# A change to a kernel

A Trainium2 kernel in raw Bass. Each change is traced through the code before it is run; then its result is given, and at the end why.

## The inputs

From the reference program:

~~~python
kernel_name = 'mk_xattn_ffn_d1_seqx_r8_068f8f'
~~~

The reference program's inputs, by name, type and shape:

~~~text
x: float32 [8, 128, 512]
ctx_4096: float32 [8, 128, 512]
L0_xattn_Wq: float32 [512, 4096]
L0_xattn_Wk: float32 [512, 512]
L0_xattn_Wv: float32 [512, 512]
L0_xattn_Wo: float32 [4096, 512]
L0_ffn_w_gate: float32 [1376, 512]
L0_ffn_w_up: float32 [1376, 512]
L0_ffn_w_down: float32 [512, 1376]
~~~

## The kernel

This version passes the check below. Parts that the changes do not touch are left out, as marked.

~~~python
from contextlib import ExitStack
import concourse.bass as bass
from concourse import mybir
F32 = mybir.dt.float32
F16 = mybir.dt.float16
I32 = mybir.dt.int32
ALU = mybir.AluOpType
ACT = mybir.ActivationFunctionType
AX = mybir.AxisListType
P = 128
B, T, H = 8, 128, 512
TOK = B * T
HC = H // P
NG, GH, D = 4, 8, 128
FF = 1376
FT = -(-FF // P)
BLK = 32
QUADS = 16
UNITS = 3 * FT
X_SCALE = 2.0 ** 6
W_SCALE = 2.0 ** 10
QKV_SCALE = 2.0 ** 6
P_SCALE = 2.0 ** 12
PROJ_OUT = QKV_SCALE / (X_SCALE * W_SCALE)
HEAD_OUT = QKV_SCALE / (P_SCALE * QKV_SCALE)
WO_OUT = 1.0 / (QKV_SCALE * W_SCALE)
SCORE = float(D) ** -0.5 / QKV_SCALE ** 2
QMAX = 65535.0
ROUND1 = 1.5 * 2.0 ** 23
SIG_STEPS = 65536.0
WMAX = 7.0
KB = 256
AHEAD = 2
Q_AHEAD = 6
STEPS = NG * QUADS
LATE = STEPS - Q_AHEAD
CAP = QMAX + 0.5 - 2.0 ** -6
SIG_TOP = 11.090339630053647
P_FIRST = 8
OQ_PIECES = [(0, 0, 2), (0, 2, 5), (0, 5, FT)] + [(b, *span) for b in range(1, B) for span in ((0, 5), (5, FT))]
X2_AT = {60: (0, 1), 61: (2, 3), 62: (4, 5), 63: (6,)}
EARLY = 4
SLOT_OF = (5, 9, 13, 25)
WO_AT = (1, 2, 3, 4, 5, 6, 13, 14)
WQ_AT = (7, 8, 8, 9, 10, 10, 11, 11)
def units_at(t, stage):
    n = t - stage
    return (EARLY + n // 2,) if n >= 0 and n % 2 == 0 and EARLY + n // 2 < UNITS else ()
def units_in(slot, stage):
    return tuple(v for v, s in enumerate(SLOT_OF) if s + stage == slot)
def wo_at(t):
    g, k = t // QUADS, t % QUADS
    return tuple((g + 1) * GH + j for j in range(GH) if WO_AT[j] == k and g < NG - 1)
def wq_at(t):
    g, k = t // QUADS, t % QUADS
    return tuple((g + 1) * GH + j for j in range(GH) if WQ_AT[j] == k and g < NG - 1)
def build(nc, x, ctx_t, wq, wk, wv, wo, w_units, w_ready, out):
    stack = ExitStack()
    with stack:
        arena = stack.enter_context(nc.sbuf_tensor("arena", [P, 204 * KB], F32))
        def f32(kb, n):
            return arena[:, kb * KB:kb * KB + n]
        def f16(kb, n):
            return arena[:, kb * KB:kb * KB + n // 2].bitcast(F16)
        def small(name, shape, dt=F32):
            return stack.enter_context(nc.sbuf_tensor(name, shape, dt))
        def sem(name):
            return stack.enter_context(nc.semaphore(name))
# ... lines 69 to 88 left out
        wgu = f16(16, 2 * FT * 1024).rearrange("p (u r n) -> p u r n", u=2 * FT, r=2)
        xln2 = f32(112, 4096).rearrange("p (b h) -> p b h", b=B)
        x2t = f32(80, 4096).rearrange("p (c t) -> p c t", c=HC)
        xq = f16(0, 8192).rearrange("p (r c t) -> p r c t", r=2, c=HC)
        up = f32(60, FT * TOK).rearrange("p (t n) -> p t n", t=FT)
        gate = f32(104, FT * TOK).rearrange("p (t n) -> p t n", t=FT)
# ... lines 95 to 98 left out
        x2t_i, up_i, gate_i, sig_i = (a.bitcast(I32) for a in (x2t, up, gate, sig))
# ... lines 100 to 110 left out
        amax = small("amax", [P, 2, 16])
        wscale = small("wscale", [P, 2, 16])
        winv = small("winv", [P, 2, 16])
        stats = small("stats", [P, 5, 2, 2 * FT + 1])
        x_worst = small("x_worst", [P, 4])
        top = small("top", [P, 4])
        spare = small("spare", [P, 1])
        top_i = top[:, :].bitcast(I32)
        y_ext = small("y_ext", [P, B, 2])
        worst = small("worst", [P, 2])
        worst_all = small("worst_all", [P, 2])
        qc = small("qc", [P, 5, 12])
        QX, QG, QU, QP, QO = range(5)
        psum = stack.enter_context(nc.psum_tensor("bank", [P, 8, 512], F32))
        banks = [psum[:, i, :] for i in range(8)]
        SC, OB, YB, QB, WB = 0, 4, 5, 6, 7
        def UP_BANK(n):
            return (4 + n) % 8
        ctx_loaded = [sem(f"ctx_loaded{c}") for c in range(HC + 1)]
        wk_loaded = [sem(f"wk_loaded{c}") for c in range(HC)]
        wv_loaded, x_loaded = sem("wv_loaded"), sem("x_loaded")
        wq_loaded = [sem("wq_loaded0"), sem("wq_loaded1")]
        wo_loaded = [sem("wo_loaded0"), sem("wo_loaded1")]
        f_loaded, w_stored = sem("f_loaded"), [sem("w_stored0"), sem("w_stored1")]
        wg_loaded, wu_loaded, wd_loaded = sem("wg_loaded"), sem("wu_loaded"), sem("wd_loaded")
        stored = sem("stored")
        ident_set, mhalf_set, stats_set, warm_set = sem("ident_set"), sem("mhalf_set"), sem("stats_set"), sem("warm_set")
        src_hi, src_lo = sem("src_hi"), sem("src_lo")
        wk_hi, wk_lo, wv_hi, wv_lo = sem("wk_hi"), sem("wk_lo"), sem("wv_hi"), sem("wv_lo")
        kv_mm, kv_hi, kv_free = sem("kv_mm"), sem("kv_hi"), sem("kv_free")
        xt_mm, xt_hi, xt_free = sem("xt_mm"), sem("xt_hi"), sem("xt_free")
        ln_stat, ln_mv = sem("ln_stat"), sem("ln_mv")
        ln_var, ln_rstd, ln_out = sem("ln_var"), sem("ln_rstd"), sem("ln_out")
        wq_hi, wq_lo, wo_hi, wo_lo = sem("wq_hi"), sem("wq_lo"), sem("wo_hi"), sem("wo_lo")
        nraw_out = sem("nraw_out")
        sc_mm, max_out, exp_out, rsum_out, norm_out = (sem(n) for n in ("sc_mm", "max_out", "exp_out", "rsum_out", "norm_out"))
        p_hi, p_lo, pt_loaded = sem("p_hi"), sem("p_lo"), [sem("pt_loaded0"), sem("pt_loaded1")]
        pv_mm, o_hi, o_lo = sem("pv_mm"), sem("o_hi"), sem("o_lo")
        wo_mm, y_add = sem("wo_mm"), sem("y_add")
        q_mm, q_hi, q_lo = sem("q_mm"), sem("q_hi"), sem("q_lo")
        amax_out, wscale_fl, wscale_out, w_norm, w_clip, w_round, w_dq, w_hi, w_lo = (
            sem(n) for n in ("amax_out", "wscale_fl", "wscale_out", "w_norm", "w_clip", "w_round", "w_dq", "w_hi", "w_lo"))
        ln2_stat, ln2_mv, ln2_var, ln2_rstd, ln2_out = (sem(n) for n in ("ln2_stat", "ln2_mv", "ln2_var", "ln2_rstd", "ln2_out"))
        x2_mm, x2_copied, y_ext_out, x2_stat = sem("x2_mm"), sem("x2_copied"), sem("y_ext_out"), sem("x2_stat")
        o_stat = sem("o_stat")
        ones_set = sem("ones_set")
        x_turned, x_top, x_diag, x_spread = (sem(n) for n in ("x_turned", "x_top", "x_diag", "x_spread"))
        worst_out, worst_red, q_inv, dve_chain = (sem(n) for n in ("worst_out", "worst_red", "q_inv", "dve_chain"))
        xq_round, xq_hi, xq_lo = (sem(n) for n in ("xq_round", "xq_hi", "xq_lo"))
        g_mm, g_free, u_mm, u_free = sem("g_mm"), sem("g_free"), sem("u_mm"), sem("u_free")
        g_round, g_arg, sig_out, sig_round, gs_out = (sem(n) for n in ("g_round", "g_arg", "sig_out", "sig_round", "gs_out"))
        top_round, top_arg, top_step, top_out = (sem(n) for n in ("top_round", "top_arg", "top_step", "top_out"))
        p_round, u_round, o_prod = sem("p_round"), sem("u_round"), sem("o_prod")
        oq_round, oq_hi, oq_lo = sem("oq_round"), sem("oq_hi"), sem("oq_lo")
        d_mm, y_ready = sem("d_mm"), sem("y_ready")
        wq_d = wq.rearrange("(c p) n -> p c n", p=P)
        wk_d = wk.rearrange("(c p) n -> p c n", p=P)
        wv_d = wv.rearrange("(c p) n -> p c n", p=P)
        ctx_d = ctx_t.rearrange("(c p) t -> p c t", p=P)
        x_d = x.rearrange("b t h -> t b h")
        out_d = out.rearrange("b t h -> t b h")
        units_d = w_units.rearrange("u p n -> p u n")
        ready_d = w_ready.rearrange("u p n -> p u n")
        block = stack.enter_context(nc.Block())
        @block.sync
        def _(sp):
            for c in range(HC):
                sp.dma_start(wkv_raw[:, 0, c], wk_d[:, c]).then_inc(wk_loaded[c], 16)
                sp.dma_start(ctx_raw[:, c, 0:512], ctx_d[:, c, 0:512]).then_inc(ctx_loaded[c], 16)
            sp.dma_start(ctx_raw[:, :, 512:TOK], ctx_d[:, :, 512:TOK]).then_inc(ctx_loaded[HC], 16)
            sp.dma_start(wkv_raw[:, 1], wv_d).then_inc(wv_loaded, 16)
            sp.dma_start(y, x_d).then_inc(x_loaded, 16)
            def load_wq(n):
                if n >= 2:
                    sp.wait_ge(wq_lo, n - 1)
                sp.dma_start(wq_raw[:, n % 2], wq_d[:, :, n * D:(n + 1) * D]).then_inc(wq_loaded[n % 2], 16)
            def load_wo(n):
                if n >= 2:
                    sp.wait_ge(wo_lo, n - 1)
                sp.dma_start(wo_raw[:, n % 2], wo[n * D:(n + 1) * D, :]).then_inc(wo_loaded[n % 2], 16)
            def load_unit(v):
                if v >= 1:
                    sp.wait_ge(w_norm, v)
                sp.dma_start(f_raw, units_d[:, v, :]).then_inc(f_loaded, 16)
            def store_unit(v):
                sp.wait_ge(w_lo, v + 1)
                sp.dma_start(ready_d[:, v, :], f_out[:, v % 2].rearrange("p r n -> p (r n)")).then_inc(w_stored[v % 2], 16)
            def turn_p(t):
                sp.wait_ge(p_lo, t + 1)
                sp.dma_start_transpose(pt_s[:, t % 2].rearrange("p r c (h t) -> p (r c h) t", h=4),
                                       p_16[:, t % 2].rearrange("p r n -> p (r n)")).then_inc(pt_loaded[t % 2], 16)
            def load_turned(dst, u, loaded):
                sp.dma_start_transpose(dst.rearrange("p r (c n) -> p (r c) n", n=P), w_ready[u]).then_inc(loaded, 16)
# ... lines 204 to 253 left out
        def _(pe):
            def three(bank, a, b, chunks, start=True, stop=True):
                last = None
                for c in range(chunks):
                    for n, (i, j) in enumerate(((0, 0), (0, 1), (1, 0))):
                        last = nc.tensor.matmul(bank, a(i, c), b(j, c), start=start and c == 0 and n == 0,
                                                stop=stop and c == chunks - 1 and n == 2)
                return last
            def k_tile(slot, n, half, g):
                pe.wait_ge(kv_free, n)
                three(banks[g][:, :], lambda r, c: wkv_s[:, 0, r, c, g * D:(g + 1) * D],
                      lambda r, c: src_t[:, slot, r, c, half * 512:(half + 1) * 512], HC).then_inc(kv_mm, 1)
            def v_tile(slot, n, tile, j):
                pe.wait_ge(kv_free, n)
                three(banks[j][:, :], lambda r, c: src_t[:, slot, r, c, tile * P:(tile + 1) * P],
                      lambda r, c: wkv_s[:, 1, r, c, :], HC).then_inc(kv_mm, 1)
            def transpose_x(b):
                pe.wait_ge(ln_out, b + 1)
                pe.wait_ge(xt_free, b + 1)
                for c in range(HC):
                    mm = nc.tensor.transpose(banks[4 + b % 4][:, c * P:(c + 1) * P], xln[:, b, c * P:(c + 1) * P], ident[:, :])
                mm.then_inc(xt_mm, 1)
            def keep_warm(n):
                for _ in range(n):
                    nc.tensor.matmul(banks[OB][:, :], warm[:, 0:P], warm[:, :], start=True, stop=True)
# ... lines 279 to 305 left out
            def q_head(f, i):
                h, pair = 2 * (f % 4) + i, f % QUADS // 4
                return three(banks[QB + f % 2][:, i * 256:i * 256 + 256],
                             lambda r, c: wq_s[:, r, c, h * D:(h + 1) * D],
                             lambda r, c: src_t[:, 5, r, c, pair * 256:(pair + 1) * 256], HC)
            def q_first(f):
                if f % QUADS < 4:
                    pe.wait_ge(wq_lo, f // QUADS * GH + 2 * (f % QUADS) + 2)
                if f >= 2:
                    pe.wait_ge(q_lo, f - 1)
                q_head(f, 0)
            def q_second(f):
                q_head(f, 1).then_inc(q_mm, 1)
            def scores(t):
# ... lines 320 to 323 left out
                for j in range(2):
                    if t >= 2:
                        pe.wait_ge(exp_out, 4 * t - 6 + 2 * j)
                    for hh in (2 * j, 2 * j + 1):
                        h = hq * 4 + hh
                        o = banks[SC + 2 * (t % 2) + j][:, (hh % 2) * 256:(hh % 2) * 256 + 256].rearrange("p (u t) -> p u t", u=2)
                        for n, (i, r) in enumerate(((0, 0), (0, 1), (1, 0))):
                            mm = nc.tensor.matmul(o, q_s[:, buf, i, h, (b % 2) * P:(b % 2) * P + P],
                                                  kv5[:, g + 1, r, :, b * P:(b + 1) * P], start=n == 0, stop=n == 2)
                mm.then_inc(sc_mm, 1)
            def head_out(t):
                g, b = t // QUADS, t % QUADS // 2
                pe.wait_ge(pt_loaded[t % 2], 16 * (t // 2 + 1))
                for c in range(2):
                    for n, (i, r) in enumerate(((0, 0), (0, 1), (1, 0))):
                        mm = nc.tensor.matmul(banks[OB][:, :], kv[:, g + 1, 2 + i, (c * B + b) * P:(c * B + b + 1) * P],
                                              pt_s[:, t % 2, r, c, :], start=c == 0 and n == 0, stop=c == 1 and n == 2)
                mm.then_inc(pv_mm, 1)
            def project(t):
                par, hq = t // QUADS % 2, t % 2
# ... lines 344 to 353 left out
                for hh in range(4):
                    mm = nc.tensor.matmul(banks[YB][:, :], o_s[:, 1, hh * P:(hh + 1) * P], wo_s[:, par, 0, hq * 4 + hh, :],
                                          start=False, stop=hq == 1 and hh == 3)
                mm.then_inc(wo_mm, 1)
            def transpose_x2(b):
                pe.wait_ge(ln2_out, b + 1)
                if b >= 2:
                    pe.wait_ge(x2_copied, b - 1)
                for c in range(HC):
                    mm = nc.tensor.transpose(banks[QB + b % 2][:, c * P:(c + 1) * P], xln2[:, b, c * P:(c + 1) * P], ident[:, :])
                mm.then_inc(x2_mm, 1)
            pe.wait_ge(xt_free, 12)
            pe.wait_ge(kv_free, 28)
# ... lines 367 to 398 left out
            pe.wait_ge(worst_out, 1)
            nc.tensor.transpose(banks[SC][0:2, 0:P], worst[:, :], ident[:, :]).then_inc(x_turned, 1)
            pe.wait_ge(ones_set, 1)
            pe.wait_ge(x_diag, 1)
            nc.tensor.matmul(banks[SC + 1][:, 0:2], ones[0:2, :], x_worst[0:2, 1:3], start=True, stop=True).then_inc(x_spread, 1)
            keep_warm(12)
            def ffn_part(m, th, t, c, bank):
                for n, (i, j) in enumerate(((0, 0), (0, 1), (1, 0))):
                    mm = nc.tensor.matmul(banks[bank][:, :], wgu[:, m * FT + t, i, c * P:(c + 1) * P],
                                          xq[:, j, c, th * 512:(th + 1) * 512],
                                          start=c == 0 and n == 0, stop=c == HC - 1 and n == 2)
                return mm
            def gate_tiles(th, first):
                for t in range(first, FT):
                    pe.wait_ge(g_free, th * FT + t + 1)
                    for c in range(HC):
                        mm = ffn_part(0, th, t, c, t % 4)
                    mm.then_inc(g_mm, 1)
            pe.wait_ge(wg_loaded, 16 * FT)
            for c in range(HC):
                pe.wait_ge(xq_lo, c + 1)
                for t in range(3):
                    mm = ffn_part(0, 0, t, c, t)
                    if c == HC - 1:
                        mm.then_inc(g_mm, 1)
            for c in range(HC):
                mm = ffn_part(0, 0, 3, c, 3)
            mm.then_inc(g_mm, 1)
            gate_tiles(0, 4)
            pe.wait_ge(g_free, FT + 1)
            for c in range(HC):
                pe.wait_ge(xq_lo, HC + c + 1)
                mm = ffn_part(0, 1, 0, c, 0)
            mm.then_inc(g_mm, 1)
            gate_tiles(1, 1)
            pe.wait_ge(wu_loaded, 16 * FT)
            for n in range(2 * FT):
                if n == 4:
                    pe.wait_ge(g_free, 2 * FT + 3)
                if n >= 8:
                    pe.wait_ge(u_free, n - 7)
                for c in range(HC):
                    mm = ffn_part(1, n // FT, n % FT, c, UP_BANK(n))
                mm.then_inc(u_mm, 1)
            pe.wait_ge(u_free, 2 * FT)
            pe.wait_ge(worst_out, 5)
            keep_warm(16)
            pe.wait_ge(wd_loaded, 16 * FT)
            for b in range(B):
                if b >= 4:
                    pe.wait_ge(y_ready, b - 3)
                for t in range(FT):
                    for i, (batch, first, end) in enumerate(OQ_PIECES):
                        if batch == b and first == t:
                            pe.wait_ge(oq_lo, i + 1)
                    for m, (h, r) in enumerate(((0, 0), (0, 1), (1, 0))):
                        mm = nc.tensor.matmul(banks[b % 4][:, :], oq[:, h, t, b * P:(b + 1) * P], wd_s[:, t, r, :],
                                              start=t == 0 and m == 0, stop=t == FT - 1 and m == 2)
                mm.then_inc(d_mm, 1)
        @block.scalar
        def _(act):
            def hi(dst, src, scale):
                return nc.scalar.activation(dst, src, ACT.Copy, scale=scale)
            def wq_upper(n):
                act.wait_ge(wq_loaded[n % 2], 16 * (n // 2 + 1))
                hi(wq_s[:, 0, :, n % GH * D:(n % GH + 1) * D], wq_raw[:, n % 2], W_SCALE).then_inc(wq_hi, 1)
            def wo_upper(n):
                act.wait_ge(wo_loaded[n % 2], 16 * (n // 2 + 1))
                hi(wo_s[:, n // GH % 2, 0, n % GH, :], wo_raw[:, n % 2], W_SCALE).then_inc(wo_hi, 1)
            def unit_hi(v):
                act.wait_ge(w_dq, v + 1)
                if v >= 2:
                    act.wait_ge(w_stored[v % 2], 16 * (v // 2))
                hi(f_out[:, v % 2, 0], f_w[:, v % 2], W_SCALE).then_inc(w_hi, 1)
            def k_hi(n, src, half, g, bank):
                act.wait_ge(kv_mm, n)
                at = half * 512 + src * TOK
                hi(kv[:, 1 + g, 0, at:at + 512], banks[bank][:, :], PROJ_OUT).then_inc(kv_hi, 1)
            def v_hi(n, col, bank):
                act.wait_ge(kv_mm, n)
                hi(kv[:, 1:5, 2, col:col + P], banks[bank][:, :].rearrange("p (g d) -> p g d", g=NG), PROJ_OUT).then_inc(kv_hi, 1)
            def xt_upper(b):
                act.wait_ge(xt_mm, b + 1)
                hi(src_t[:, 5, 0, :, b * P:(b + 1) * P], banks[4 + b % 4][:, :].rearrange("p (c t) -> p c t", c=HC),
                   X_SCALE).then_inc(xt_hi, 1)
            def q_upper(f):
                act.wait_ge(q_mm, f + 1)
                head = 2 * (f % 4)
                hi(q_s[:, f // 4 % 2, 0, head:head + 2, :], banks[QB + f % 2][:, :].rearrange("p (h t) -> p h t", h=2),
                   PROJ_OUT).then_inc(q_hi, 1)
            def exps(t):
                if t >= 2:
                    act.wait_ge(p_lo, t - 1)
                act.wait_ge(max_out, t + 1)
                for hh in range(4):
                    bank = banks[SC + 2 * (t % 2) + hh // 2]
                    nc.scalar.activation(p_s[:, t % 2, :, hh, :],
                                         bank[:, (hh % 2) * 256:(hh % 2) * 256 + 256].rearrange("p (c t) -> p c t", c=2), ACT.Exp,
                                         bias=nmax[:, hh:hh + 1], scale=SCORE,
                                         accum_out=psums[:, t % 2, hh:hh + 1]).then_inc(exp_out, 1)
            def p_upper(t):
                act.wait_ge(norm_out, t + 1)
                hi(p_16[:, t % 2, 0, :], p_s[:, t % 2].rearrange("p c h t -> p (c h t)"), 1.0).then_inc(p_hi, 1)
            def copy_x2(b):
                act.wait_ge(x2_mm, b + 1)
                nc.scalar.activation(x2t[:, :, b * P:(b + 1) * P], banks[QB + b % 2][:, :].rearrange("p (c t) -> p c t", c=HC),
                                     ACT.Copy, scale=1.0).then_inc(x2_copied, 1)
# ... lines 506 to 510 left out
            act.wait_ge(ctx_loaded[HC], 16)
            hi(src_t[:, 0, 0, :, 512:TOK], ctx_raw[:, :, 512:TOK], X_SCALE).then_inc(src_hi, 1)
            act.wait_ge(wv_loaded, 16)
            hi(wkv_s[:, 1, 0], wkv_raw[:, 1], W_SCALE).then_inc(wv_hi, 1)
# ... lines 515 to 561 left out
            copy_x2(B - 1)
            def rounded(dst, src, q):
                return nc.scalar.activation(dst, src, ACT.Identity, scale=qc[:, q, 6:7], bias=qc[:, q, 7:8])
            def xq_half(i):
                act.wait_ge(xq_round, i + 1)
                hi(xq[:, 0, i % HC, (i // HC) * 512:(i // HC) * 512 + 512], x2t_i[:, i % HC, (i // HC) * 512:(i // HC) * 512 + 512],
                   0.5).then_inc(xq_hi, 1)
            act.wait_ge(x2_copied, 8)
            act.wait_ge(q_inv, 1)
            for i in range(2 * HC):
                c, th = i % HC, i // HC
                rounded(x2t_i[:, c, th * 512:(th + 1) * 512], x2t[:, c, th * 512:(th + 1) * 512], QX).then_inc(xq_round, 1)
                if i >= 1:
                    xq_half(i - 1)
# ... lines 576 to 578 left out
            def gate_round(t):
                rounded(gate_i[:, t, :], gate[:, t, :], QG).then_inc(g_round, 1)
            act.wait_ge(q_inv, 2)
            rounded(top_i[:, 0:1], worst_all[:, 0:1], QG).then_inc(top_round, 1)
            gate_round(0)
            gate_round(1)
            for t in range(FT):
                if t + 2 < FT:
                    gate_round(t + 2)
                if t == 0:
                    act.wait_ge(top_arg, 1)
                    nc.scalar.activation(top[:, 2:3], top[:, 1:2], ACT.Sigmoid).then_inc(top_step, 1)
                    act.wait_ge(top_step, 1)
                    nc.scalar.activation(top_i[:, 3:4], top[:, 2:3], ACT.Copy, scale=SIG_STEPS).then_inc(top_step, 1)
                act.wait_ge(g_arg, t + 1)
                nc.scalar.activation(sig[:, t % 4, :], sig[:, t % 4, :], ACT.Sigmoid).then_inc(sig_out, 1)
                act.wait_ge(sig_out, t + 1)
                nc.scalar.activation(sig_i[:, t % 4, :], sig[:, t % 4, :], ACT.Copy, scale=SIG_STEPS).then_inc(sig_round, 1)
            def p_rounded(t):
                rounded(gate_i[:, t, :], gate[:, t, :], QP).then_inc(p_round, 1)
            act.wait_ge(q_inv, 3)
            for t in range(P_FIRST):
                p_rounded(t)
            act.wait_ge(q_inv, 4)
            for t in range(FT):
                rounded(up_i[:, t, :], up[:, t, :], QU).then_inc(u_round, 1)
                if t + P_FIRST < FT:
                    p_rounded(t + P_FIRST)
            def oq_half(i):
                b, first, end = OQ_PIECES[i]
                act.wait_ge(oq_round, i + 1)
                hi(oq[:, 0, first:end, b * P:(b + 1) * P], up_i[:, first:end, b * P:(b + 1) * P], 0.5).then_inc(oq_hi, 1)
            act.wait_ge(q_inv, 5)
            for i, (b, first, end) in enumerate(OQ_PIECES):
                rounded(up_i[:, first:end, b * P:(b + 1) * P], up[:, first:end, b * P:(b + 1) * P], QO).then_inc(oq_round, 1)
                if i >= 1:
                    oq_half(i - 1)
            oq_half(len(OQ_PIECES) - 1)
        @block.vector
        def _(dve):
            def lo(dst, src, part, scale):
                return nc.vector.scalar_tensor_tensor(out=dst, in0=src, scalar=scale, in1=part, op0=ALU.mult, op1=ALU.subtract)
            chained = [0]
            def chain(instruction):
                chained[0] += 1
                instruction.then_inc(dve_chain, 1)
                dve.wait_ge(dve_chain, chained[0])
            dve.sem_inc(kv_free, 4)
            dve.sem_inc(xt_free, 4)
            dve.sem_inc(g_free, 3)
            nc.vector.memset(mhalf[:, :], -0.5).then_inc(mhalf_set, 1)
            nc.vector.memset(stats[:, :, :, :], 0.0).then_inc(stats_set, 1)
            dve.wait_ge(stats_set, 1)
            def k_lo(n, src, half, g, bank):
                dve.wait_ge(kv_hi, n)
                at = half * 512 + src * TOK
                lo(kv[:, 1 + g, 1, at:at + 512], banks[bank][:, :], kv[:, 1 + g, 0, at:at + 512], PROJ_OUT).then_inc(kv_free, 1)
            def v_lo(n, col, bank):
                dve.wait_ge(kv_hi, n)
                lo(kv[:, 1:5, 3, col:col + P], banks[bank][:, :].rearrange("p (g d) -> p g d", g=NG),
                   kv[:, 1:5, 2, col:col + P], PROJ_OUT).then_inc(kv_free, 1)
            def xt_lower(b):
                dve.wait_ge(xt_hi, b + 1)
                cols = slice(b * P, (b + 1) * P)
                lo(src_t[:, 5, 1, :, cols], banks[4 + b % 4][:, :].rearrange("p (c t) -> p c t", c=HC), src_t[:, 5, 0, :, cols],
                   X_SCALE).then_inc(xt_free, 1)
            def wq_lower(n):
                dve.wait_ge(wq_hi, n + 1)
                at = slice(n % GH * D, (n % GH + 1) * D)
                lo(wq_s[:, 1, :, at], wq_raw[:, n % 2], wq_s[:, 0, :, at], W_SCALE).then_inc(wq_lo, 1)
            def wo_lower(n):
                dve.wait_ge(wo_hi, n + 1)
                par, j = n // GH % 2, n % GH
                lo(wo_s[:, par, 1, j, :], wo_raw[:, n % 2], wo_s[:, par, 0, j, :], W_SCALE).then_inc(wo_lo, 1)
            def q_lower(f):
                dve.wait_ge(q_hi, f + 1)
                buf, head = f // 4 % 2, 2 * (f % 4)
                lo(q_s[:, buf, 1, head:head + 2, :], banks[QB + f % 2][:, :].rearrange("p (h t) -> p h t", h=2),
                   q_s[:, buf, 0, head:head + 2, :], PROJ_OUT).then_inc(q_lo, 1)
            def maxima(t):
                dve.wait_ge(sc_mm, t + 1)
                s = SC + 2 * (t % 2)
                nc.vector.tensor_reduce(nraw[:, :], psum[:, s:s + 2, :].rearrange("p b (h t) -> p (b h) t", h=2),
                                        AX.X, ALU.max, negate=True).then_inc(nraw_out, 1)
                dve.wait_ge(nraw_out, t + 1)
                nc.vector.tensor_scalar(nmax[:, :], nraw[:, :], SCORE, None, ALU.mult).then_inc(max_out, 1)
            def p_lower(t):
                dve.wait_ge(p_hi, t + 1)
                lo(p_16[:, t % 2, 1, :], p_s[:, t % 2].rearrange("p c h t -> p (c h t)"), p_16[:, t % 2, 0, :], 1.0).then_inc(p_lo, 1)
            def reciprocals(t):
                dve.wait_ge(exp_out, 4 * t + 4)
                nc.vector.reciprocal(rsum[:, t % 2, :], psums[:, t % 2, :]).then_inc(rsum_out, 1)
            def unit_scales(v):
                s = v % 2
                dve.wait_ge(f_loaded, (v + 1) * 16)
                if v >= 2:
                    dve.wait_ge(w_dq, v - 1)
                nc.vector.tensor_reduce(amax[:, s, :], f_raw.rearrange("p (n k) -> p n k", k=BLK), AX.X, ALU.max,
                                        apply_absolute_value=True).then_inc(amax_out, 1)
                dve.wait_ge(amax_out, v + 1)
                nc.vector.tensor_scalar(wscale[:, s, :], amax[:, s, :], 1.0 / WMAX, 1e-12, ALU.mult, ALU.max).then_inc(wscale_fl, 1)
                dve.wait_ge(wscale_fl, v + 1)
                nc.vector.reciprocal(winv[:, s, :], wscale[:, s, :]).then_inc(wscale_out, 1)
            def unit_round(v):
                w = f_w[:, v % 2, :]
                dve.wait_ge(w_norm, v + 1)
                nc.vector.tensor_scalar(w, w, ROUND1, ROUND1 - WMAX - 1, ALU.add, ALU.max).then_inc(w_clip, 1)
                dve.wait_ge(w_clip, v + 1)
                nc.vector.tensor_scalar(w, w, ROUND1 + WMAX, ROUND1, ALU.min, ALU.subtract).then_inc(w_round, 1)
            def unit_lo(v):
                dve.wait_ge(w_hi, v + 1)
                lo(f_out[:, v % 2, 1], f_w[:, v % 2], f_out[:, v % 2, 0], W_SCALE).then_inc(w_lo, 1)
            def y_extremes(b):
                nc.vector.tensor_reduce(y_ext[:, b, 0:1], y[:, b, :], AX.X, ALU.max)
                nc.vector.tensor_reduce(y_ext[:, b, 1:2], y[:, b, :], AX.X, ALU.min).then_inc(y_ext_out, 1)
            def ln2_stats(b):
                dve.wait_ge(y_add, (NG - 1) * B + b + 1)
                nc.vector.bn_stats(bn[:, b, :], y[:, b, :]).then_inc(ln2_stat, 1)
                dve.wait_ge(ln2_stat, b + 1)
                nc.vector.bn_aggr(mv[:, b, :], bn[:, b, :]).then_inc(ln2_mv, 1)
                dve.wait_ge(ln2_mv, b + 1)
                nc.vector.tensor_scalar(veps[:, b:b + 1], mv[:, b, 1:2], 1e-5, None, ALU.add).then_inc(ln2_var, 1)
                if b == B - 1:
                    y_extremes(b)
            def ln2_apply(b):
                dve.wait_ge(ln2_rstd, b + 1)
                nc.vector.tensor_scalar(xln2[:, b, :], y[:, b, :], mv[:, b, 0:1], rstd[:, b:b + 1], ALU.subtract, ALU.mult).then_inc(ln2_out, 1)
                if b < B - 1:
                    y_extremes(b)
                dve.wait_ge(y_ext_out, b + 1)
                nc.vector.tensor_scalar(stats[:, QX, :, b], y_ext[:, b, :], mv[:, b, 0:1], rstd[:, b:b + 1],
                                        ALU.subtract, ALU.mult).then_inc(x2_stat, 1)
            def add_y(t):
                b = t % QUADS // 2
                dve.wait_ge(wo_mm, t + 1)
                nc.vector.scalar_tensor_tensor(out=y[:, b, :], in0=banks[YB][:, :], scalar=WO_OUT, in1=y[:, b, :],
                                               op0=ALU.mult, op1=ALU.add).then_inc(y_add, 1)
            for c in range(HC):
                dve.wait_ge(wk_hi, c + 1)
# ... lines 718 to 720 left out
            dve.wait_ge(src_hi, HC + 1)
            lo(src_t[:, 0, 1, :, 512:TOK], ctx_raw[:, :, 512:TOK], src_t[:, 0, 0, :, 512:TOK], X_SCALE).then_inc(src_lo, 1)
            dve.wait_ge(wv_hi, 1)
            lo(wkv_s[:, 1, 1], wkv_raw[:, 1], wkv_s[:, 1, 0], W_SCALE).then_inc(wv_lo, 1)
            for slot in range(32):
                if slot == 8:
# ... lines 727 to 729 left out
                    dve.wait_ge(ln_mv, B)
                    nc.vector.tensor_scalar(veps[:, :], mv[:, :, 1], 1e-5, None, ALU.add).then_inc(ln_var, 1)
                    dve.wait_ge(ln_rstd, 1)
                    for b in range(B):
                        nc.vector.tensor_scalar(xln[:, b, :], y[:, b, :], mv[:, b, 0:1], rstd[:, b:b + 1],
                                                ALU.subtract, ALU.mult).then_inc(ln_out, 1)
                if slot == 24:
                    q_lower(0)
# ... lines 738 to 804 left out
            def worst_of(q, n):
                if q == QX:
                    nc.vector.tensor_reduce(worst[:, 0:1], stats[:, q, 0, 0:n + 1], AX.X, ALU.max)
                    red = nc.vector.tensor_reduce(worst[:, 1:2], stats[:, q, 1, 0:n + 1], AX.X, ALU.min, negate=True)
                elif q == QP:
                    nc.vector.tensor_scalar(worst[:, 0:1], stats[:, q, 0, 0:1], 0.0, None, ALU.max)
                    red = nc.vector.tensor_reduce(worst[:, 1:2], stats[:, q, 1, 0:n + 1], AX.X, ALU.max)
                else:
                    red = nc.vector.tensor_reduce(worst[:, :], stats[:, q, :, 0:n + 1], AX.X, ALU.max)
                red.then_inc(worst_out, 1)
            def quantiser(q, floor, sign=1.0):
                c, above, below = qc[:, q, :], worst_all[:, 0:1], worst_all[:, 1:2]
                chain(nc.vector.tensor_scalar(c[:, 2:3], above, below, floor, ALU.add, ALU.max))
                chain(nc.vector.reciprocal(c[:, 4:5], c[:, 2:3]))
                nc.vector.tensor_scalar(c[:, 6:7], c[:, 4:5], sign * QMAX, None, ALU.mult)
                chain(nc.vector.tensor_scalar(c[:, 8:9], c[:, 4:5], -QMAX, None, ALU.mult))
                nc.vector.tensor_scalar(c[:, 11:12], above, c[:, 8:9], None, ALU.mult)
                chain(nc.vector.tensor_scalar(c[:, 5:6], below, c[:, 8:9], ROUND1, ALU.mult, ALU.subtract))
                chain(nc.vector.tensor_scalar(c[:, 0:1], c[:, 5:6], ROUND1, c[:, 11:12], ALU.add, ALU.add))
                nc.vector.tensor_scalar(c[:, 7:8], c[:, 0:1], -CAP, CAP, ALU.min, ALU.add).then_inc(q_inv, 1)
            def scale_of(q, worth):
                chain(nc.vector.tensor_scalar(qc[:, q, 3:4], qc[:, q, 2:3], worth, 1.0 / QMAX, ALU.mult, ALU.mult))
            def floor_of(q, worth):
                chain(nc.vector.reciprocal(qc[:, q, 0:1], worth))
                chain(nc.vector.tensor_scalar(qc[:, q, 1:2], qc[:, q, 0:1], QMAX * 1e-12, None, ALU.mult))
            dve.wait_ge(x2_stat, B)
            worst_of(QX, B)
            dve.wait_ge(x_turned, 1)
            nc.vector.tensor_reduce(x_worst[0:2, 0:1], banks[SC][0:2, 0:P], AX.X, ALU.max).then_inc(x_top, 1)
            dve.wait_ge(x_top, 1)
            nc.vector.tensor_scalar(x_worst[0:2, 1:3], ident[0:2, 0:2], x_worst[0:2, 0:1], None, ALU.mult).then_inc(x_diag, 1)
            dve.wait_ge(x_spread, 1)
            chain(nc.vector.tensor_copy(worst_all[:, :], banks[SC + 1][:, 0:2]))
            quantiser(QX, QMAX * 1e-12)
            scale_of(QX, 1.0)
            chain(nc.vector.tensor_scalar(qc[:, QX, 9:10], qc[:, QX, 3:4], 2.0 / W_SCALE, None, ALU.mult))
            for i in range(2 * HC):
                c, cols = i % HC, slice((i // HC) * 512, (i // HC) * 512 + 512)
                dve.wait_ge(xq_hi, i + 1)
                lo(xq[:, 1, c, cols], x2t_i[:, c, cols], xq[:, 0, c, cols], 0.5).then_inc(xq_lo, 1)
            floor_of(QG, qc[:, QX, 9:10])
            def evacuate(dst, q, n, bank, mm_sem, free_sem):
                th, t = n // FT, n % FT
                dve.wait_ge(mm_sem, n + 1)
                nc.vector.tensor_scalar(dst[:, t, th * 512:(th + 1) * 512], banks[bank][:, :], 1.0, None,
                                        ALU.mult, ALU.max, accum_out=stats[:, q, 0, n:n + 1])
                nc.vector.tensor_reduce(stats[:, q, 1, n:n + 1], banks[bank][:, :], AX.X, ALU.min, negate=True).then_inc(free_sem, 1)
            for n in range(2 * FT):
                evacuate(gate, QG, n, n % FT % 4, g_mm, g_free)
            dve.wait_ge(g_free, 2 * FT + 3)
            worst_of(QG, 2 * FT)
            dve.wait_ge(worst_red, 1)
            quantiser(QG, qc[:, QG, 1:2])
            scale_of(QG, qc[:, QX, 9:10])
            dve.wait_ge(top_round, 1)
            nc.vector.tensor_scalar(top[:, 1:2], top_i[:, 0:1], qc[:, QG, 3:4], SIG_TOP, ALU.mult, ALU.min).then_inc(top_arg, 1)
            def sigmoid_input(t):
                dve.wait_ge(g_round, t + 1)
                if t >= 4:
                    dve.wait_ge(gs_out, t - 3)
                nc.vector.tensor_scalar(sig[:, t % 4, :], gate_i[:, t, :], qc[:, QG, 3:4], SIG_TOP, ALU.mult, ALU.min).then_inc(g_arg, 1)
            def gate_product(t):
                dve.wait_ge(sig_round, t + 1)
                nc.vector.tensor_tensor_reduce(gate[:, t, :], sig_i[:, t % 4, :], gate_i[:, t, :], -1.0, 0.0,
                                               ALU.mult, ALU.max, stats[:, QP, 1, t:t + 1]).then_inc(gs_out, 1)
            sigmoid_input(0)
            chain(nc.vector.tensor_scalar(qc[:, QG, 10:11], qc[:, QG, 3:4], 1.0 / SIG_STEPS, None, ALU.mult))
            floor_of(QP, qc[:, QG, 10:11])
            for t in range(FT):
                if t + 1 < FT:
                    sigmoid_input(t + 1)
                evacuate(up, QU, t, UP_BANK(t), u_mm, u_free)
                if t >= 1:
                    gate_product(t - 1)
                if t == 2:
                    dve.wait_ge(top_step, 2)
                    nc.vector.tensor_tensor(stats[:, QP, 0, 0:1], top_i[:, 3:4], top_i[:, 0:1], ALU.mult).then_inc(top_out, 1)
            gate_product(FT - 1)
            dve.wait_ge(top_out, 1)
            dve.wait_ge(gs_out, FT)
            worst_of(QP, FT)
            evacuate(up, QU, FT, UP_BANK(FT), u_mm, u_free)
            dve.wait_ge(worst_red, 2)
            quantiser(QP, qc[:, QP, 1:2], -1.0)
            scale_of(QP, qc[:, QG, 10:11])
            for n in range(FT + 1, 2 * FT):
                evacuate(up, QU, n, UP_BANK(n), u_mm, u_free)
            dve.wait_ge(u_free, 2 * FT)
            worst_of(QU, 2 * FT)
            dve.wait_ge(worst_red, 3)
            quantiser(QU, qc[:, QG, 1:2])
            scale_of(QU, qc[:, QX, 9:10])
            chain(nc.vector.tensor_tensor(qc[:, QU, 10:11], qc[:, QU, 3:4], qc[:, QP, 3:4], ALU.mult))
            floor_of(QO, qc[:, QU, 10:11])
            def product(t):
                dve.wait_ge(u_round, t + 1)
                dve.wait_ge(p_round, t + 1)
                nc.vector.tensor_tensor_reduce(up[:, t, :], up_i[:, t, :], gate_i[:, t, :], 1.0, 0.0, ALU.mult, ALU.max,
                                               stats[:, QO, 0, t:t + 1]).then_inc(o_prod, 1)
            product(0)
            for t in range(FT):
                if t + 1 < FT:
                    product(t + 1)
                dve.wait_ge(o_prod, t + 1)
                nc.vector.tensor_reduce(stats[:, QO, 1, t:t + 1], up[:, t, :], AX.X, ALU.min, negate=True).then_inc(o_stat, 1)
            dve.wait_ge(o_stat, FT)
            worst_of(QO, FT)
            dve.wait_ge(worst_red, 4)
            quantiser(QO, qc[:, QO, 1:2])
            scale_of(QO, qc[:, QU, 10:11])
            chain(nc.vector.tensor_scalar(qc[:, QO, 9:10], qc[:, QO, 3:4], 2.0 / W_SCALE, None, ALU.mult))
            for i in range(len(OQ_PIECES) + 4):
                if i < len(OQ_PIECES):
                    b, first, end = OQ_PIECES[i]
                    cols = slice(b * P, (b + 1) * P)
                    dve.wait_ge(oq_hi, i + 1)
                    lo(oq[:, 1, first:end, cols], up_i[:, first:end, cols], oq[:, 0, first:end, cols], 0.5).then_inc(oq_lo, 1)
                if i >= 6 and i % 2 == 0:
                    d = (i - 6) // 2
                    dve.wait_ge(d_mm, d + 1)
                    nc.vector.scalar_tensor_tensor(out=y[:, d, :], in0=banks[d % 4][:, :], scalar=qc[:, QO, 9:10], in1=y[:, d, :],
                                                   op0=ALU.mult, op1=ALU.add).then_inc(y_ready, 1)
        @block.gpsimd
        def _(pool):
            nc.gpsimd.memset(ident[:, :], 0.0).then_inc(ident_set, 1)
            nc.gpsimd.memset(warm[:, :], 0.0).then_inc(warm_set, 1)
            pool.wait_ge(ident_set, 1)
            nc.gpsimd.affine_select(out=ident[:, :], in_=ident[:, :], compare_op=ALU.not_equal, fill=1.0, base=0,
                                    pattern=[[-1, P]], channel_multiplier=1).then_inc(ident_set, 1)
            def normalise(t):
                pool.wait_ge(rsum_out, t + 1)
                for hh in range(4):
                    done = nc.gpsimd.tensor_scalar(p_s[:, t % 2, :, hh, :], p_s[:, t % 2, :, hh, :], rsum[:, t % 2, hh:hh + 1], P_SCALE,
                                                   ALU.mult, ALU.mult)
                done.then_inc(norm_out, 1)
            def wq_upper(n):
                j = n % GH
                pool.wait_ge(q_mm, (n // GH - 1) * QUADS + 13 + j // 2)
                pool.wait_ge(wq_loaded[j % 2], 16 * (n // 2 + 1))
                nc.gpsimd.tensor_scalar(wq_s[:, 0, :, j * D:(j + 1) * D], wq_raw[:, j % 2], W_SCALE, 1.0,
                                        ALU.mult, ALU.mult).then_inc(wq_hi, 1)
            def blocks(ap):
                return ap.rearrange("p (n k) -> p n k", k=BLK)
            def spread(scales):
                return scales.unsqueeze(2).to_broadcast([P, H // BLK, BLK])
            def unit_normalise(v):
                s = v % 2
                pool.wait_ge(wscale_out, v + 1)
                if v >= 2:
                    pool.wait_ge(w_lo, v - 1)
                nc.gpsimd.tensor_tensor(blocks(f_w[:, s, :]), blocks(f_raw), spread(winv[:, s, :]), ALU.mult).then_inc(w_norm, 1)
            def unit_dequantise(v):
                w = blocks(f_w[:, v % 2, :])
                pool.wait_ge(w_round, v + 1)
                nc.gpsimd.tensor_tensor(w, w, spread(wscale[:, v % 2, :]), ALU.mult).then_inc(w_dq, 1)
            def ln2_root(b):
                pool.wait_ge(ln2_var, b + 1)
                nc.gpsimd.tensor_tensor(rstd[:, b:b + 1], veps[:, b:b + 1], mhalf[:, b:b + 1], ALU.pow).then_inc(ln2_rstd, 1)
            for slot in range(32):
                if slot == 8:
                    pool.wait_ge(mhalf_set, 1)
                    pool.wait_ge(ln_var, 1)
                    nc.gpsimd.tensor_tensor(rstd[:, :], veps[:, :], mhalf[:, :], ALU.pow).then_inc(ln_rstd, 1)
                if slot == 24:
                    normalise(0)
# ... lines 970 to 972 left out
                    unit_normalise(v)
                for v in units_in(slot, 2):
                    unit_dequantise(v)
            for t in range(STEPS):
                for v in units_at(t, 1):
                    unit_normalise(v)
                for v in units_at(t, 2):
                    unit_dequantise(v)
                for n in wq_at(t):
                    wq_upper(n)
                if t + AHEAD < STEPS:
                    normalise(t + AHEAD)
                if t >= STEPS - QUADS + 2 and t % 2 == 0:
                    ln2_root(t % QUADS // 2 - 1)
            ln2_root(B - 1)
            def all_reduce(n):
                pool.wait_ge(worst_out, n)
                nc.gpsimd.partition_all_reduce(worst_all[:, :], worst[:, :], P, bass.bass_isa.ReduceOp.max).then_inc(worst_red, 1)
            for n in (2, 3, 4, 5):
                all_reduce(n)
def kernel(**inputs):
    import numpy as _np
    import concourse.bacc as _bacc
    from concourse import mybir as _mybir
    from concourse.bass_utils import run_bass_kernel_spmd as _run
    given = {name: _np.asarray(a) for name, a in inputs.items()}
    def padded(w, axis):
        width = [(0, 0), (0, 0)]
        width[axis] = (0, FT * P - FF)
        return _np.pad(w, width)
    gate, up = (padded(given[n], 0).reshape(FT, P, H) for n in ("L0_ffn_w_gate", "L0_ffn_w_up"))
    down = padded(given["L0_ffn_w_down"], 1).reshape(HC, P, FT, P).transpose(2, 1, 0, 3).reshape(FT, P, H)
    laid_out = {
        "x": given["x"],
        "ctx_t": given["ctx_4096"].transpose(2, 0, 1).reshape(H, TOK),
        "wq": given["L0_xattn_Wq"],
        "wk": given["L0_xattn_Wk"],
        "wv": given["L0_xattn_Wv"],
        "wo": given["L0_xattn_Wo"],
        "w_units": _np.concatenate([gate, up, down]),
    }
    nc = _bacc.Bacc("TRN2", target_bir_lowering=False, num_devices=1)
    arrays, args = {}, []
    for name, a in laid_out.items():
        arrays[f"in_{name}"] = _np.ascontiguousarray(a)
        args.append(nc.dram_tensor(f"in_{name}", a.shape, _mybir.dt.from_np(a.dtype), kind="ExternalInput").ap())
    args.append(nc.dram_tensor("w_ready", (UNITS, P, 2 * H), F16, kind="Internal").ap())
    args.append(nc.dram_tensor("out_0", (B, T, H), F32, kind="ExternalOutput").ap())
    build(nc, *args)
    r = _run(nc, [arrays], core_ids=[0])
    return r.results[0]["out_0"]
~~~

## The check

Each version is built for the chip and then run in the instruction-level simulator with its race detector on. The run must end, and the outputs must be finite and agree with the reference within bounds. A version can fail by a data race, a semaphore race, a deadlock, NaN or inf, wrong values, a read of memory that it has not written, or a refusal by the build. The simulator fills memory that was never written with NaN and refuses most reads of bytes that still belong to an earlier tile.

## Change 1, to the kernel above

~~~diff
--- before.py
+++ after.py
@@ -36,7 +36,7 @@
 LATE = STEPS - Q_AHEAD
 CAP = QMAX + 0.5 - 2.0 ** -6
 SIG_TOP = 11.090339630053647
-P_FIRST = 8
+FOLDS = ((0, 1), (2, 3), (4, 5), (6, 7), (8, 9))
 OQ_PIECES = [(0, 0, 2), (0, 2, 5), (0, 5, FT)] + [(b, *span) for b in range(1, B) for span in ((0, 5), (5, FT))]
 X2_AT = {60: (0, 1), 61: (2, 3), 62: (4, 5), 63: (6,)}
 EARLY = 4
@@ -126,6 +126,9 @@
         SC, OB, YB, QB, WB = 0, 4, 5, 6, 7
         def UP_BANK(n):
             return (4 + n) % 8
+        def u_int(t):
+            pair = (0, 2, 6)[t % 3]
+            return psum[:, pair:pair + 2, :].rearrange("p b n -> p (b n)").bitcast(I32)
         ctx_loaded = [sem(f"ctx_loaded{c}") for c in range(HC + 1)]
         wk_loaded = [sem(f"wk_loaded{c}") for c in range(HC)]
         wv_loaded, x_loaded = sem("wv_loaded"), sem("x_loaded")
@@ -160,7 +163,7 @@
         g_mm, g_free, u_mm, u_free = sem("g_mm"), sem("g_free"), sem("u_mm"), sem("u_free")
         g_round, g_arg, sig_out, sig_round, gs_out = (sem(n) for n in ("g_round", "g_arg", "sig_out", "sig_round", "gs_out"))
         top_round, top_arg, top_step, top_out = (sem(n) for n in ("top_round", "top_arg", "top_step", "top_out"))
-        p_round, u_round, o_prod = sem("p_round"), sem("u_round"), sem("o_prod")
+        p_round, u_round, o_prod, o_fold = sem("p_round"), sem("u_round"), sem("o_prod"), sem("o_fold")
         oq_round, oq_hi, oq_lo = sem("oq_round"), sem("oq_hi"), sem("oq_lo")
         d_mm, y_ready = sem("d_mm"), sem("y_ready")
         wq_d = wq.rearrange("(c p) n -> p c n", p=P)
@@ -437,12 +440,21 @@
                     pe.wait_ge(g_free, 2 * FT + 3)
                 if n >= 8:
                     pe.wait_ge(u_free, n - 7)
+                if n < 2 * FT - 1:
+                    for c in range(HC):
+                        mm = ffn_part(1, n // FT, n % FT, c, UP_BANK(n))
+                    mm.then_inc(u_mm, 1)
+            for half in range(2):
                 for c in range(HC):
-                    mm = ffn_part(1, n // FT, n % FT, c, UP_BANK(n))
+                    for n, (i, j) in enumerate(((0, 0), (0, 1), (1, 0))):
+                        mm = nc.tensor.matmul(banks[UP_BANK(2 * FT - 1)][:, half * 256:half * 256 + 256],
+                                              wgu[:, 2 * FT - 1, i, c * P:(c + 1) * P],
+                                              xq[:, j, c, 512 + half * 256:768 + half * 256],
+                                              start=c == 0 and n == 0, stop=c == HC - 1 and n == 2)
                 mm.then_inc(u_mm, 1)
-            pe.wait_ge(u_free, 2 * FT)
+            pe.wait_ge(u_free, 2 * FT + 1)
             pe.wait_ge(worst_out, 5)
-            keep_warm(16)
+            keep_warm(10)
             pe.wait_ge(wd_loaded, 16 * FT)
             for b in range(B):
                 if b >= 4:
@@ -597,13 +609,15 @@
             def p_rounded(t):
                 rounded(gate_i[:, t, :], gate[:, t, :], QP).then_inc(p_round, 1)
             act.wait_ge(q_inv, 3)
-            for t in range(P_FIRST):
+            for t in range(FT):
                 p_rounded(t)
             act.wait_ge(q_inv, 4)
-            for t in range(FT):
-                rounded(up_i[:, t, :], up[:, t, :], QU).then_inc(u_round, 1)
-                if t + P_FIRST < FT:
-                    p_rounded(t + P_FIRST)
+            rounded(u_int(0)[:, 0:512], up[:, 0, 0:512], QU).then_inc(u_round, 1)
+            rounded(u_int(0)[:, 512:TOK], up[:, 0, 512:TOK], QU).then_inc(u_round, 1)
+            for t in range(1, FT):
+                if t >= 3:
+                    act.wait_ge(o_prod, t - 2)
+                rounded(u_int(t), up[:, t, :], QU).then_inc(u_round, 1)
             def oq_half(i):
                 b, first, end = OQ_PIECES[i]
                 act.wait_ge(oq_round, i + 1)
@@ -611,7 +625,9 @@
             act.wait_ge(q_inv, 5)
             for i, (b, first, end) in enumerate(OQ_PIECES):
                 rounded(up_i[:, first:end, b * P:(b + 1) * P], up[:, first:end, b * P:(b + 1) * P], QO).then_inc(oq_round, 1)
-                if i >= 1:
+                if i < 3:
+                    oq_half(i)
+                elif i >= 4:
                     oq_half(i - 1)
             oq_half(len(OQ_PIECES) - 1)
         @block.vector
@@ -843,6 +859,13 @@
                 dve.wait_ge(xq_hi, i + 1)
                 lo(xq[:, 1, c, cols], x2t_i[:, c, cols], xq[:, 0, c, cols], 0.5).then_inc(xq_lo, 1)
             floor_of(QG, qc[:, QX, 9:10])
+            def evacuate_half(half):
+                n = 2 * FT - 1
+                part = banks[UP_BANK(n)][:, half * 256:half * 256 + 256]
+                dve.wait_ge(u_mm, n + half + 1)
+                nc.vector.tensor_scalar(up[:, FT - 1, 512 + half * 256:768 + half * 256], part, 1.0, None,
+                                        ALU.mult, ALU.max, accum_out=stats[:, QU, 0, n + half:n + half + 1])
+                nc.vector.tensor_reduce(stats[:, QU, 1, n + half:n + half + 1], part, AX.X, ALU.min, negate=True).then_inc(u_free, 1)
             def evacuate(dst, q, n, bank, mm_sem, free_sem):
                 th, t = n // FT, n % FT
                 dve.wait_ge(mm_sem, n + 1)
@@ -887,27 +910,36 @@
             dve.wait_ge(worst_red, 2)
             quantiser(QP, qc[:, QP, 1:2], -1.0)
             scale_of(QP, qc[:, QG, 10:11])
-            for n in range(FT + 1, 2 * FT):
+            for n in range(FT + 1, 2 * FT - 1):
                 evacuate(up, QU, n, UP_BANK(n), u_mm, u_free)
-            dve.wait_ge(u_free, 2 * FT)
+            evacuate_half(0)
+            evacuate_half(1)
+            dve.wait_ge(u_free, 2 * FT + 1)
             worst_of(QU, 2 * FT)
             dve.wait_ge(worst_red, 3)
             quantiser(QU, qc[:, QG, 1:2])
             scale_of(QU, qc[:, QX, 9:10])
             chain(nc.vector.tensor_tensor(qc[:, QU, 10:11], qc[:, QU, 3:4], qc[:, QP, 3:4], ALU.mult))
             floor_of(QO, qc[:, QU, 10:11])
-            def product(t):
-                dve.wait_ge(u_round, t + 1)
-                dve.wait_ge(p_round, t + 1)
-                nc.vector.tensor_tensor_reduce(up[:, t, :], up_i[:, t, :], gate_i[:, t, :], 1.0, 0.0, ALU.mult, ALU.max,
-                                               stats[:, QO, 0, t:t + 1]).then_inc(o_prod, 1)
-            product(0)
-            for t in range(FT):
-                if t + 1 < FT:
-                    product(t + 1)
-                dve.wait_ge(o_prod, t + 1)
-                nc.vector.tensor_reduce(stats[:, QO, 1, t:t + 1], up[:, t, :], AX.X, ALU.min, negate=True).then_inc(o_stat, 1)
-            dve.wait_ge(o_stat, FT)
+            def product(t, first, end, col, rounds):
+                dve.wait_ge(u_round, rounds)
+                return nc.vector.tensor_tensor_reduce(up[:, t, first:end], u_int(t)[:, first:end], gate_i[:, t, first:end], 1.0, 0.0,
+                                                      ALU.mult, ALU.max, stats[:, QO, 0, col:col + 1])
+            def lowest(src, col):
+                nc.vector.tensor_reduce(stats[:, QO, 1, col:col + 1], src, AX.X, ALU.min, negate=True).then_inc(o_stat, 1)
+            dve.wait_ge(p_round, FT)
+            product(0, 0, 512, FT, 1)
+            product(0, 512, TOK, 0, 2).then_inc(o_prod, 1)
+            for t in range(1, FT):
+                product(t, 0, TOK, t, t + 2).then_inc(o_prod, 1)
+            for k, (a, _) in enumerate(FOLDS[:-1]):
+                dve.wait_ge(o_fold, k + 1)
+                lowest(gate[:, a, :], k)
+            dve.wait_ge(o_prod, FT)
+            lowest(up[:, FT - 1, :], len(FOLDS))
+            dve.wait_ge(o_fold, len(FOLDS))
+            lowest(gate[:, FOLDS[-1][0], :], len(FOLDS) - 1)
+            dve.wait_ge(o_stat, len(FOLDS) + 1)
             worst_of(QO, FT)
             dve.wait_ge(worst_red, 4)
             quantiser(QO, qc[:, QO, 1:2])
@@ -988,8 +1020,12 @@
             def all_reduce(n):
                 pool.wait_ge(worst_out, n)
                 nc.gpsimd.partition_all_reduce(worst_all[:, :], worst[:, :], P, bass.bass_isa.ReduceOp.max).then_inc(worst_red, 1)
-            for n in (2, 3, 4, 5):
+            for n in (2, 3, 4):
                 all_reduce(n)
+            for a, b in FOLDS:
+                pool.wait_ge(o_prod, b + 1)
+                nc.gpsimd.tensor_tensor(gate[:, a, :], up[:, a, :], up[:, b, :], ALU.min).then_inc(o_fold, 1)
+            all_reduce(5)
 def kernel(**inputs):
     import numpy as _np
     import concourse.bacc as _bacc
~~~

### Trace

1. Hunks in order.
- Constants: `P_FIRST` goes and `FOLDS` arrives. `FT = 11`, so the five pairs cover tiles 0 to 9.
- `u_int(t)`: an int32 view of PSUM banks (0,1), (2,3) or (6,7).
- Semaphore `o_fold` is added.
- PE: up tile n = 21 is split into two 256-column halves with two `u_mm` increments; it waits `u_free` 23, then `keep_warm(10)`.
- ACT: all eleven `p_rounded` come first; the u rounding goes to `u_int`, guarded by `o_prod`; `oq_half` is reordered.
- DVE: `evacuate_half`, `product` with column ranges, and `lowest` over folds.
- Pool: five `min` folds into `gate[:, a, :]` between all_reduce 4 and 5.

2. Counts of `u_mm` and `u_free`. The loop still runs n = 0..21, with the matmuls guarded by `if n < 2 * FT - 1`, so n = 0..20 give `u_mm` = 21. The halves give 22 and 23. `evacuate_half(half)` waits `n + half + 1` = 22, 23. `u_free` gets 21 from `evacuate` (11 in the first loop plus its follower n = 11, then 12..20) and 2 from the halves, 23 in all. PE and DVE both wait `2 * FT + 1` = 23. These counts agree.

3. Is the bank of tile 21 free when PE writes it? `UP_BANK(21)` = 25 % 8 = 1. The earlier user is n = 13, and the trip n = 21 still runs `pe.wait_ge(u_free, n - 7)` = 14. That closes the reuse.

4. Do the two halves share a bank? Both address `banks[UP_BANK(2 * FT - 1)][:, half * 256:half * 256 + 256]`, bank 1, columns 0..255 and 256..511. After half 0, `mm.then_inc(u_mm, 1)` brings 22 and PE goes straight on to half 1's twelve matmuls, with no wait between them. On DVE, `evacuate_half(0)` runs after `dve.wait_ge(u_mm, 22)` and reads `part`, bank 1 columns 0..255, twice (a `tensor_scalar` and a `tensor_reduce`).
The bytes are disjoint, but the bank and all four quadrants are the same. The Trainium skill's PSUM page says a TensorE write and a VectorE read in one bank × quadrant raise `PSUM_COLLISION` even at disjoint columns, and that the guard must be by bank. Nothing orders half 1's writes against half 0's reads: PE's next wait is `u_free` 23, after its writes.

5. Can timing hide it? If DVE is several tiles behind, half 1 may be finished by then. PE cannot enter n = 21 until `u_free` is 14, after which DVE has seven evacuations left (14..20), each two passes of 512 elements from PSUM, about 1.3 µs, near 9 µs. PE's tile 21 takes about 12 × 512 / 2.4 GHz = 2.6 µs. If PE is really held at that wait, the overlap does not happen. If PE is not that far ahead, DVE stands at `u_mm` 22 and starts exactly as half 1 starts. DVE evacuates at about 1.3 µs per tile against PE's 2.6 µs, so from n = 12 on it gains on PE; splitting the last tile only pays if DVE arrives early. In either case no semaphore enforces an order.

6. Does half 1's `start` damage half 0? `start=True` on half 1 clears bank 1's written bits, but half 0's accumulation is already finished and data is not cleared. Values are unharmed.

7. `u_int` writes. ACT first writes banks 0 and 1 after `q_inv` 4, which follows DVE's wait of `u_free` 23, so all banks are drained. An int32 output is a 4-byte PSUM write, as required, and 1024 words span two adjacent banks. PE's `keep_warm(10)` uses bank 4, outside every pair. `product` has one PSUM input (`u_int`) and one SBUF input (`gate_i`), which is legal.

8. Reuse of pairs. t = 1 takes (2,3), t = 2 takes (6,7), and t = 3 returns to (0,1) with `act.wait_ge(o_prod, 1)`, incremented by the second half of product 0. t = 10 takes (2,3), last read by product 7, which is `o_prod` 8 = `t - 2`. For tile 0, DVE reads bank 0 after `u_round` 1 while ACT writes bank 1: different banks. The later waits `t + 2` reach 12, and ACT gives 2 + 10 = 12. No cycle is seen: product t needs round t, round t needs product t - 3.

9. Pool folds. Fold (8,9) waits `o_prod` 10, so products 8 and 9 are written and `gate_i[:, 8]` has been read. `gate[:, a]` is then rewritten and `lowest` waits `o_fold` k + 1. Pool's reads of `up` end before ACT overwrites it after `q_inv` 5, since DVE waits `o_fold` 5. Pool touches SBUF only.

10. Stats. QU columns 21 and 22 fit the size `2 * FT + 1` = 23. For QO row 0, columns 0..10 and 11 are all written; row 1 has columns 0..5, and 6..11 stay at the memset 0.0. `worst_of(QO, FT)` reads 0..11, and a zero was already included there. The minimum over folds plus tile 10 covers every tile. `o_stat` reaches 6 = `len(FOLDS) + 1`.

11. `oq_half` order: i = 0, 1, 2 at once, none at 3, then 3..15 for i = 4..16, and 16 last; the 17 pieces appear in order. The PE down matmuls into bank 0 wait `oq_lo` 1, which comes after all products.

12. SP's loads of the down weights and the `wd_s` placement are left out, so whether some wait there still uses `u_mm` 22 cannot be settled.

13. Weighing. Counts, pair rotation, folds and values hold. The one fault is step 4: PE writes bank 1 columns 256..511 while DVE may read bank 1 columns 0..255, with no order between them. It would be met as a PSUM bank conflict. The remaining doubt is whether the detector works at bank granularity on disjoint columns, or only on an overlap that really occurs in time.

Verdict before the run: it fails with a data race (chance of passing: 36 in 100).

### Result

The version was refused by the build.

~~~text
AssertionError: tensor_tensor on nc.gpsimd: min with in0 dt.float32, in1 dt.float32 and out dt.float32 has no Pool-engine datapath: with a floating-point out the Pool engine runs only pow, or add, subtract and mult on floating-point inputs (neuron-cc: NCC_IBIR766 "the Pool engine only supports pow/add/subtract/mult for float TensorTensor", or NCC_IXCG966 / NCC_IXCG083 when in0 is a 32- or 64-bit integer); use nc.vector.tensor_tensor
  line 1057, in kernel: build(nc, *args)
  line 959, in build: @block.gpsimd
  line 1027, in _: nc.gpsimd.tensor_tensor(gate[:, a, :], up[:, a, :], up[:, b, :], ALU.min).then_inc(o_fold, 1)
~~~

## Trying a fix

The message refuses `nc.gpsimd.tensor_tensor(gate[:, a, :], up[:, a, :], up[:, b, :], ALU.min)`: both inputs and the output are float32, and for a floating-point output Pool runs only pow, or add, subtract and mult. Change 1 brought this line in with its fold loop in the Pool block, so the build stops before anything is simulated. The other printed Pool `tensor_tensor` calls use `ALU.mult` or `ALU.pow` and were already accepted, so the slip stands in one place. A repair that keeps the `lowest` loop needs an exact elementwise minimum with the same five results and five `o_fold` increments. An integer view would not order negative floats correctly, so the folds move to `nc.vector`, as the message proposes. They go before the `lowest` loop, each behind `o_prod` b + 1; the `o_fold` waits then separate every fold from its reader.

~~~diff
--- before.py
+++ after.py
@@ -933,4 +933,7 @@
             for t in range(1, FT):
                 product(t, 0, TOK, t, t + 2).then_inc(o_prod, 1)
+            for a, b in FOLDS:
+                dve.wait_ge(o_prod, b + 1)
+                nc.vector.tensor_tensor(gate[:, a, :], up[:, a, :], up[:, b, :], ALU.min).then_inc(o_fold, 1)
             for k, (a, _) in enumerate(FOLDS[:-1]):
                 dve.wait_ge(o_fold, k + 1)
@@ -1023,7 +1026,4 @@
             for n in (2, 3, 4):
                 all_reduce(n)
-            for a, b in FOLDS:
-                pool.wait_ge(o_prod, b + 1)
-                nc.gpsimd.tensor_tensor(gate[:, a, :], up[:, a, :], up[:, b, :], ALU.min).then_inc(o_fold, 1)
             all_reduce(5)
 def kernel(**inputs):
~~~

VectorE takes a float32 minimum of two SBUF tensors, so the refusal should go. All eleven `o_prod` increments precede the folds in DVE order, `o_fold` still reaches 5 and `o_stat` 6, and Pool's `all_reduce(5)` keeps its own wait, so no cycle appears. No space is added. The main doubt was hidden by the refusal: the halves of up tile 21 share bank 1 without an order between PE's writes and DVE's reads, which a bank-wide detector would report. Chance of passing: 62 in 100.

The patched version failed with a data race.

~~~text
PsumBankConflict: PSUM bank conflict (core 0): DVE READ(bank) and the earlier PE WRITE(bank) both use PSUM bank 1, partitions 0-31, and nothing orders them: the earlier instruction is PE instruction #4478 and engine DVE is only synchronized with PE instructions through #4466. Two engines may not access one 2048-byte PSUM bank within the same 32-partition quadrant at the same time, reads included and whether or not their bytes overlap (here partitions 0-127 on PE and 0-127 on DVE): the bank is one single-ported RAM per partition and the hardware does not arbitrate. On trn2 the NEFF runs to completion and NRT reports TRAINIUM_NC_ERROR_TYPE_PSUM_COLLISION (NRT_EXEC_COMPLETED_WITH_ERR, code 1004), a colliding read can return corrupted data and a colliding Activation or DVE write is mostly dropped; measured for every pairing of a PE write, an Activation read or write and a DVE read or write in one block, clean across quadrants and across banks. Order the two with a semaphore wait, or put them on different banks. (neuron-cc's scheduler fences such pairs, in a pass concourse does not run; T
~~~

### A second try, on top of the first

The first fault is gone: the build accepts the folds on DVE, and the bank conflict that the refusal hid now shows, as step 4 of the trace found. The message, cut at its end, names a PE write and a DVE read of bank 1. `UP_BANK(21)` is 25 % 8 = 1 for both halves. The read by `evacuate_half(0)` rests on `u_mm` 22, likely PE #4466; #4478 lies twelve instructions on, which is half 1's four chunks of three matmuls. PE waits for nothing between the halves. A wait for `u_free` 22 there would order them, but would stop PE until half 0 is evacuated. Giving half 1 bank 2 keeps the overlap. That bank's earlier tile is n = 14, so PE must wait for `u_free` 15 before half 1.

~~~diff
--- before.py
+++ after.py
@@ -446,7 +446,8 @@
                     mm.then_inc(u_mm, 1)
             for half in range(2):
+                pe.wait_ge(u_free, 2 * FT - 8 + half)
                 for c in range(HC):
                     for n, (i, j) in enumerate(((0, 0), (0, 1), (1, 0))):
-                        mm = nc.tensor.matmul(banks[UP_BANK(2 * FT - 1)][:, half * 256:half * 256 + 256],
+                        mm = nc.tensor.matmul(banks[UP_BANK(2 * FT - 1 + half)][:, half * 256:half * 256 + 256],
                                               wgu[:, 2 * FT - 1, i, c * P:(c + 1) * P],
                                               xq[:, j, c, 512 + half * 256:768 + half * 256],
@@ -862,5 +863,5 @@
             def evacuate_half(half):
                 n = 2 * FT - 1
-                part = banks[UP_BANK(n)][:, half * 256:half * 256 + 256]
+                part = banks[UP_BANK(n + half)][:, half * 256:half * 256 + 256]
                 dve.wait_ge(u_mm, n + half + 1)
                 nc.vector.tensor_scalar(up[:, FT - 1, 512 + half * 256:768 + half * 256], part, 1.0, None,
~~~

Half 0 stays in bank 1 behind `u_free` 14, and half 1 takes bank 2 behind `u_free` 15, so DVE's reads of one half no longer meet PE's writes of the other. DVE reaches `u_free` 15 from tile 14, whose matmuls PE issued earlier, so no cycle arises. Counts stay at 23, and ACT enters bank 2 only after both evacuations. What remains is a fault in the later phase or in left-out lines, such as the load of the down weights. Chance of passing: 82 in 100.

The patched version passed the check.

The last run confirms both cures together: the minimum folds on DVE, and half 1 in bank 2 behind `u_free` 15. The patched version was not run on a chip. Given up is Pool's share: DVE now does five folds and six `lowest` passes, against eleven reductions before the change. Reducing each tile of `up` directly would drop `o_fold`. At half 0 the new wait, for 14, repeats the one of trip 21.

## Why change 1 failed

Two rules decide the case. The message of the build gives the first: for a floating-point output, Pool's `tensor_tensor` has pow, add, subtract and mult, and no other operation. It is a rule about engine, operation and dtype, so no count or wait could have helped. Before the change DVE took these minima with `tensor_reduce`, and Pool had none.

The second rule is that of the Trainium skill's PSUM page: a TensorE write and a VectorE read must be ordered whenever they share a bank and a quadrant, whichever columns they touch. Before the change, up tile 21 was a single `u_mm` increment, given after its last matmul, so DVE read the bank only once PE was through with it. The split gave DVE leave to read after half 0 while PE still had half 1 to write in that bank.

On a chip. The build refuses this version, so no program exists and nothing reaches a chip.

The trace in hindsight. Step 9 went wrong. It tested the folds for ordering and closed operand legality with "Pool touches SBUF only". That settles the memory, not whether the engine has `ALU.min` for float32. The printed Pool calls, all `mult` or `pow` for `tensor_tensor`, showed that `min` was new there and needed its own check. The exact list is in the message. Step 13 was therefore also wrong to call step 4 the one fault, and the verdict named the wrong kind of failure for this version: the result was a refusal by the build, not a data race.

Step 4's fault is real. The refusal hid it, and the run of the first try reported it. The doubt of step 13 is settled as well: the detector works by bank and quadrant and asks for an order, whether or not the bytes overlap. So the question of step 5, whether timing hides the overlap, could not save the version. The patched version does not have this fault.

Step 10 is imprecise. Row 0 of QO and both rows of QU used to include a zero, in columns 11 and 22. Those columns now hold real statistics, so that memset zero is gone. The patched version does the same and passes.

To carry over. When a change puts an elementwise instruction on the Pool engine, check the pair of ALU operation and dtypes against what that engine accepts, as well as the memory and the ordering. A float32 `min` in `nc.gpsimd.tensor_tensor` is refused. A refusal also hides what comes after it: when a tile is split so that one engine may read the first part early, order the two engines wherever they share a PSUM bank and a quadrant, or give the second part another bank whose last reader is waited for.
